# A change to a kernel

A Trainium2 kernel in Tile. Each change is traced through the code before it is run; then its result is given, and at the end why.

## The kernel

This version passes the check below. Parts that the changes do not touch are left out, as marked.

~~~python
import math
from contextlib import ExitStack
import concourse.bass as bass
import concourse.tile as tile
from concourse import mybir
from concourse.bass import ds
from concourse.masks import make_identity
from concourse._compat import with_exitstack
F32 = mybir.dt.float32
I32 = mybir.dt.int32
I16 = mybir.dt.int16
U8 = mybir.dt.uint8
BF16 = mybir.dt.bfloat16
AF = mybir.ActivationFunctionType
OP = mybir.AluOpType
AX = mybir.AxisListType
ENG = mybir.EngineType
PSUM = bass.MemoryType.PSUM
P = 128
S = 64
V = 32
V3 = 3 * V
D = S + V3
TB = 5
BG = 25
EG = BG * TB * P
BT = 3
EB = BT * P
W = 16
Q = 4
SB = 4 * BT
SIDE = SB
AHEAD = 5 * SB
NF = 4
MARGIN = 128
NO = 16
NWT = 224
NPR = 2 * S + 3 * V3
ROWS = 4 * W
ROW = 4 * D
OFF_FIRST = 63
OFF_EVERY = 54
OFF_LEAD = 51
OFF_MARGIN = 2
LOT = 32
RAWS = 20
RAW_FIRST = 24
RAW_EVERY = 30
RAW_STEPS = [RAW_FIRST + RAW_EVERY * r for r in range(RAWS)]
RAW_TILES = (0, 1, 3, 4)
RAW_TILE0 = Q * RAW_FIRST
CYC = [(i, (i + 1) % 3, (i + 2) % 3) for i in range(3)]
PIECE = {k: n for n, k in enumerate(
# ... lines 54 to 76 left out
):
    nc = tc.nc
    N = x.shape[0]
    NT = attr.shape[1]
    NP = NT * P
    G = src.shape[0]
    GT = src.shape[2]
    TT = G * GT
    NB = -(-TT // BT)
    RATE = round(N / NB)
    assert NP >= N - 1 + W
    consts = ctx.enter_context(tc.tile_pool(name="consts", bufs=1))
    dram = ctx.enter_context(tc.tile_pool(name="dram", bufs=1, space=bass.MemoryType.DRAM))
    h_tab = dram.tile([N, D], F32, name="h_tab")
    NG = -(-NB // NO)
    bounds = dram.tile([1, NG * NO], I32, name="bounds")
    raw_tab = dram.tile([RAWS, P, Q * D], F32, name="raw_tab")
    of_tile = dram.tile([1, NB * BT], I32, name="of_tile")
    least = dram.tile([1, 1], I32, name="least")
# ... lines 96 to 98 left out
    rel = consts.tile([P, TT], I16, name="rel")
    rows = consts.tile([NG, NO], I32, name="rows")
    early = consts.tile([1, 1], F32, name="early")
    zero = consts.tile([P, 1], F32, name="zero")
    nc.vector.memset(zero, 0.0)
    ones = consts.tile([1, P], F32, name="ones")
    nc.vector.memset(ones, 1.0)
    again = consts.tile([1, 1], I32, name="again")
    redo = consts.tile([1, 1], I32, name="redo")
    loads = ctx.enter_context(tc.tile_pool(name="loads", bufs=2))
    ends = ctx.enter_context(ExitStack())
    ends_pool = ends.enter_context(tc.tile_pool(name="ends", bufs=1))
    def quads(halves):
        out = []
        for t in range(0, max(halves), 2):
            out.append([(half, u) for half in range(2) for u in range(t, t + 2) if u < halves[half]])
        return out
    CT = 2 * SIDE
    chunks = [(c, (SIDE, SIDE)) for c in range(0, TT - CT + 1, CT)]
    left = len(chunks) * CT
    if left < TT:
        assert BT <= TT - left < 2 * BT
        chunks.append((left, (BT, TT - left - BT)))
    def tile_of(c, half, u):
        return chunks[c][0] + u // BT * 2 * BT + half * BT + u % BT
    steps = []
    for c, (_, halves) in enumerate(chunks):
        for i, slots in enumerate(quads(halves)):
            steps.append((c, i, [(tile_of(c, half, u), half, u) for half, u in slots]))
    slot_of = {}
    for _, _, tiles in steps:
        for t, _, _ in tiles:
            slot_of[t] = len(slot_of)
    aheads = {}
    def ahead(t):
        a0 = t // AHEAD * AHEAD
        if a0 not in aheads:
            n = min(AHEAD, TT - a0)
            idx = loads.tile([P, AHEAD], I32, name="idx")
            eat = loads.tile([P, AHEAD, 4], F32, name="eat")
            k = 0
            while k < n:
                g, u = divmod(a0 + k, GT)
                m = min(n - k, GT - u)
# ... lines 143 to 148 left out
    def index(t):
        a0, idx, _ = ahead(t)
        return idx[:, t - a0:t - a0 + 1]
    def by_slots(out, of, n, f):
        m = n // SB
        for u in range(2 * BT if m else 0):
            o, i = out[:, u // 2 * Q + u % 2:u // 2 * Q + u % 2 + 1], of[:, u // BT * 2 * BT + u % BT:][:, :1]
            f(bass.AP(tensor=o.tensor, offset=o.offset,
                      ap=[o.ap[0], [SB * o.ap[1][0], m], [2 * o.ap[1][0], 2], *o.ap[2:]]),
              bass.AP(tensor=i.tensor, offset=i.offset,
                      ap=[i.ap[0], [SB * i.ap[1][0], m], [BT * i.ap[1][0], 2], *i.ap[2:]]),
              u // BT * 2, m)
        return m * SB
    ess = {}
    def load_chunk(c, queue=nc.sync):
        if c in ess:
            return
        t0, halves = chunks[c]
        es = ess[c] = loads.tile([2 * S, SIDE * P], F32, name="es")
        for half, n in enumerate(halves):
            to = es[half * S:(half + 1) * S]
            e0 = (t0 + half * BT) * P
            if n < BT:
                queue.dma_start(to[:, :n * P], es_t[:, e0:e0 + n * P])
# ... lines 173 to 179 left out
    ident = consts.tile([P, P], F32, name="ident")
    make_identity(nc, ident)
    iota_i = consts.tile([P, P], I32, name="iota_i")
    nc.gpsimd.iota(iota_i, pattern=[[1, P]], base=0, channel_multiplier=0)
    eps = consts.tile([P, 1], F32, name="eps")
    nc.vector.memset(eps, 1e-5)
    assert all(T % 6 == 0 for T in RAW_STEPS)
    raw_of = {T: r for r, T in enumerate(RAW_STEPS)}
    raw_cols = consts.tile([P, RAWS, 5], I32, name="raw_cols")
    lo_of = consts.tile([P, RAWS, 5], I32, name="lo_of")
    hi_of = consts.tile([P, RAWS, 5], I32, name="hi_of")
    iota_p = consts.tile([P, P], F32, name="iota_p")
    l1v = consts.tile([V3, V3], F32, name="l1v")
    nc.vector.memset(l1v, 0.0)
    def load_raw_columns(a, b):
        for r in range(a, b):
            t = steps[RAW_STEPS[r]][2][0][0]
            assert [u for u, _, _ in steps[RAW_STEPS[r]][2]] == [t + k for k in RAW_TILES]
            assert divmod(t, GT) == (r, RAW_TILE0 - 5 * r) and t + 5 <= (r + 1) * GT
        of = src[a][:, RAW_TILE0 - 5 * a:][:, :5]
        nc.sync.dma_start(raw_cols[:, a:b],
                          bass.AP(tensor=of.tensor, offset=of.offset,
                                  ap=[of.ap[0], [P * GT - 5, b - a], [1, 5]]))
    w1 = consts.tile([2 * S, 2 * S], F32, name="w1")
    nc.vector.memset(w1, 0.0)
    w2 = consts.tile([2 * S, NWT], F32, name="w2")
    l2 = consts.tile([P, 11, V3], F32, name="l2")
    nc.vector.memset(l2, 0.0)
    share = ends_pool.tile([1, NB], I32, name="share")
    nc.gpsimd.iota(share, pattern=[[RATE, NB]], base=0, channel_multiplier=0)
    row0 = ends_pool.tile([1, TT], I32, name="row0")
    bases_row = ends_pool.tile([1, NB], I32, name="bases_row")
    def load_bases():
        nc.vector.tensor_copy(bases_row, row0[:, :(NB - 1) * BT + 1:BT])
        nc.sync.dma_start(bounds[:, :NB], bases_row)
        even = NB // NO
        nc.sync.dma_start(rows[:even], bounds[0, :even * NO].rearrange("(g k) -> g k", k=NO))
        if even < NG:
            nc.sync.dma_start(rows[even:, :NB - even * NO], bounds[:, even * NO:NB])
    U = 4
    dt = ends_pool.tile([P, TT], I32, name="dt")
    lo = ends_pool.tile([P, NB], F32, name="lo")
    CH = 4 * U * P
    starts = list(range(0, N, CH))
    with tc.tile_pool(name="nodes", bufs=len(starts)) as nodes, tc.tile_pool(
        name="nodes_ps", bufs=6, space=PSUM
    ) as nps, tc.tile_pool(name="z_ps", bufs=2, space=PSUM) as zps:
        loaded = []
        def times(n, w):
            return bass.AP(tensor=w.tensor, offset=w.offset, ap=[[0, n], *w.ap])
        def load(c0):
            cn = min(CH, N - c0)
            quarters = 4 if cn == CH else 1
            assert quarters == 4 or cn <= U * P
            xa = nodes.tile([P, CH], F32, name="xa")
            nc.sync.dma_start(xa[:S, :cn], xs_t[:, c0:c0 + cn])
            nc.sync.dma_start(xa[S:, :cn], xv_t[:2 * V, c0:c0 + cn])
            xz = nodes.tile([P, U * P], F32, name="xz")
# ... lines 238 to 243 left out
        def load_maps():
            raw = ends_pool.tile([2 * S, NWT], F32, name="raw")
            for half in range(2):
                r = slice(half * S, (half + 1) * S)
                nc.sync.dma_start(w1[r, r], fc_w1)
            nc.sync.dma_start(raw, times(2, fc_w2))
            return raw
        def bases():
            base_f = ends_pool.tile([1, NB], F32, name="base_f")
            nc.vector.tensor_copy(base_f, bases_row)
            for b0 in range(0, NB, U * P):
                b1 = min(NB, b0 + U * P)
                ps = nps.tile([P, U, P], F32, name="hp").rearrange("p u c -> p (u c)")
                nc.tensor.matmul(ps[:, :b1 - b0], ones, base_f[:, b0:b1], start=True, stop=True)
                nc.scalar.copy(lo[:, b0:b1], ps[:, :b1 - b0])
            nc.vector.tensor_sub(share, bases_row, share)
            nc.vector.tensor_reduce(early, share, AX.X, OP.min)
            nc.vector.tensor_scalar(early, early, -float(MARGIN), None, op0=OP.is_lt)
        load_raw_columns(0, 4)
        at = consts.tile([P, NT], F32, name="at")
        nc.scalar.dma_start(at, attr)
        l1 = consts.tile([P, P], F32, name="l1")
        nc.vector.memset(l1, 0.0)
        l1z = consts.tile([P, P], F32, name="l1z")
        nc.vector.memset(l1z, 0.0)
        nc.scalar.dma_start(l1[:S, :S], lin1_ws)
        wv4 = ends_pool.tile([P, V], F32, name="wv4")
# ... lines 271 to 277 left out
        ath = consts.tile([P, NT], F32, name="ath")
# ... lines 279 to 289 left out
        def scale():
            for m, of, by in scales:
                nc.vector.tensor_scalar_mul(m, of, by)
            scales.clear()
        def gather_raw(r):
            rg = nodes.tile([P, Q, D], F32, name="raw_rows", bufs=10)
            for t, k in enumerate(RAW_TILES):
                nc.gpsimd.indirect_dma_start(
                    out=rg[:, t, :], out_offset=None, in_=x,
                    in_offset=bass.IndirectOffsetOnAxis(ap=raw_cols[:, r, k:k + 1], axis=0))
            nc.scalar.dma_start(raw_tab[r], rg.rearrange("p t d -> p (t d)"))
        raws = list(range(RAWS))
        for k, c0 in enumerate(starts):
# ... lines 303 to 306 left out
            ht = nodes.tile([P, 4 * U, D], F32, name="ht", bufs=3)
            nt = -(-cn // P)
            first = c0 // P
            full = cn // P
            for t0 in range(0, nt, U):
                ps = nps.tile([P, U, P], F32, name="hp")
                for t in range(t0, min(t0 + U, nt)):
                    n = min(P, cn - t * P)
                    nc.tensor.matmul(ps[:n, t - t0], xa[:, t * P:t * P + n], l1,
                                     start=True, stop=True)
                k = min(U, full - t0)
                nc.vector.tensor_mul(
                    ht[:, t0:t0 + k, :P], ps[:, :k],
                    at[:, first + t0:first + t0 + k, None].to_broadcast([P, k, P]))
                if t0 + k < nt <= t0 + U:
                    n = cn - full * P
                    nc.vector.tensor_scalar(ht[:n, full, :P], ps[:n, full - t0],
                                            at[:n, first + full:first + full + 1], None, op0=OP.mult)
            pz = zps.tile([P, U, 4, V], F32, name="pz")
# ... lines 326 to 344 left out
            if cn > full * P:
                nc.scalar.dma_start(h_tab[c0 + full * P:c0 + cn, :], ht[:n, full])
            for _ in range(3 if c0 < starts[-1] else len(raws)):
                gather_raw(raws.pop(0))
    for i in range(3):
# ... lines 350 to 360 left out
    scs = consts.tile([S, V3], F32, name="scs")
    nc.sync.dma_start(scs, sc_ws)
    scales.append((scs, scs, 1.0 / math.sqrt(S)))
    scv = consts.tile([V3, V3], F32, name="scv")
    nc.vector.memset(scv, 0.0)
    wv3 = ends_pool.tile([V3, V], F32, name="wv3")
# ... lines 367 to 372 left out
    for w, name in ((lin2_ws, "w2s"), (lin2_wv, "w2v")):
        n = w.shape[0] // V
        of_l2[name] = ends_pool.tile([P, n, w.shape[1]], F32, name=name)
        for a in range(4):
# ... lines 377 to 388 left out
    for to, part, pieces, w, r0, c0, by in maps:
        for k, piece in enumerate(pieces):
            four, at_p = divmod(PIECE[piece], 4)
            m = terms.setdefault((to, part, four), len(terms))
            at_r = at_p * V
            r = l2[at_r:at_r + V, m, c0:c0 + w.shape[1]]
            of = of_l2["w2s" if w is lin2_ws else "w2v"]
            scales.append((r, of[at_r:at_r + V, r0 // V + k], by))
    assert len(terms) == 11
    def relative(out, of, b0, m):
        l = lo[:, b0:b0 + 1]
        nc.vector.tensor_tensor(
            out, of, bass.AP(tensor=l.tensor, offset=l.offset,
                             ap=[l.ap[0], [4 * l.ap[1][0], m], [l.ap[1][0], 2]]), op=OP.subtract)
# ... lines 403 to 408 left out
    sums = ctx.enter_context(tc.tile_pool(name="sums", bufs=1))
    acc = sums.tile([V3, 2, NP], F32, name="acc")
    ZP = 16
    assert NP % ZP == 0
    def clear(k):
        c = slice(k * (NP // ZP), (k + 1) * (NP // ZP))
        nc.scalar.copy(acc[:, :, c], zero[:V3, :, None].to_broadcast([V3, 2, NP // ZP]))
    def hidden(pool, psum, es, halves, t0, n):
        ph = psum.tile([2 * S, Q * P], F32, name="ph", tag="misc")
        hid = pool.tile([2 * S, Q * P], F32, name="hid")
        ends = [max(0, min(n, m - t0)) for m in halves]
        assert ends[0] >= ends[1]
        for k, c0, c1 in ((2 * S, 0, ends[1]), (S, ends[1], ends[0])):
            if c1 > c0:
                c = slice(c0 * P, c1 * P)
                nc.tensor.matmul(ph[:k, c], w1[:k, :k], es[:k, t0 * P + c0 * P:t0 * P + c1 * P],
                                 start=True, stop=True)
                nc.scalar.activation(hid[:k, c], ph[:k, c], AF.Silu, scale=1.0 / math.sqrt(64))
        return hid
    def gather(pool, idx):
        hg = pool.tile([P, Q, D], F32, name="hg")
        for t, i in enumerate(idx):
            nc.gpsimd.indirect_dma_start(
                out=hg[:, t, :], out_offset=None, in_=h_tab,
                in_offset=bass.IndirectOffsetOnAxis(ap=i, axis=0))
        return hg
    def weights(psum, hid, slots):
        pw = psum.tile([P, Q, 256], F32, name="pw")
        n = len(slots)
        for t in sorted(range(n), key=lambda t: (slots[t][1], slots[t][0])):
            half, c = slots[t]
            r = slice(half * S, (half + 1) * S)
            nc.tensor.matmul(pw[:, t, :NWT], hid[r, c * P:(c + 1) * P], w2[r],
                             start=True, stop=True)
        return pw
    def products(pool, pw, hg, n, between=None):
        pr = pool.tile([P, Q, NPR], F32, name="pr", bufs=3)
# ... lines 446 to 453 left out
            between.pop(0)()
        for k, first in enumerate(("D0", "C0", "B0")):
            first = PIECE[first] * V
            nc.vector.tensor_mul(
                pr[:, :n, first:first + V3].rearrange("p t (i c) -> p t i c", i=3),
                pw[:, :n, None, 2 * S + k * V:2 * S + (k + 1) * V].to_broadcast([P, n, 3, V]),
                hg[:, :n, S:].rearrange("p t (i c) -> p t i c", i=3))
            if between:
                between.pop(0)()
        return pr
    def select(pool, r, e):
        oh = pool.tile([P, W], F32, name="oh")
        nc.vector.tensor_tensor(oh, r.to_broadcast([P, W]), iota, op=OP.is_equal)
        sel = pool.tile([P, 1, 4, W], F32, name="sel1")
        nc.vector.tensor_mul(sel, oh[:, None, None, :].to_broadcast([P, 1, 4, W]),
                             e[:, None, :, None].to_broadcast([P, 1, 4, W]))
        return sel
    sorted_eat = {}
    def by_slot(t):
        a0, _, eat = ahead(t)
        if a0 not in sorted_eat:
            n = min(AHEAD, TT - a0)
            eas = loads.tile([P, AHEAD, 4], F32, name="eas")
            m = by_slots(eas, eat, n, lambda o, i, b0, m: nc.scalar.copy(o, i))
            for k in range(m, n):
                o = slot_of[a0 + k] - a0
                nc.scalar.copy(eas[:, o], eat[:, k])
            sorted_eat[a0] = eas
        return sorted_eat[a0]
    def one_hot(pw, tiles):
        n = len(tiles)
        t0 = slot_of[tiles[0][0]]
        oh = pw[:, :n, NWT:NWT + W]
        nc.vector.tensor_tensor(oh, rel[:, t0:t0 + n, None].to_broadcast([P, n, W]),
                                iota[:, None, :].to_broadcast([P, n, W]), op=OP.is_equal)
        return oh
    def select_quad(pool, oh, tiles, by=None):
        n = len(tiles)
        u = slot_of[tiles[0][0]] % AHEAD
        e = by_slot(tiles[0][0])[:, u:u + n]
        if by is not None:
            scaled = pool.tile([P, Q, 4], F32, name="scaled", bufs=1)
            nc.vector.tensor_mul(scaled, e, by[:, :, None].to_broadcast([P, Q, 4]))
            e = scaled
        sel = pool.tile([P, Q, 4, W], F32, name="sel", bufs=3)
        nc.vector.tensor_mul(
            sel[:, :n], oh[:, :, None, :].to_broadcast([P, n, 4, W]),
            e[:, :, :, None].to_broadcast([P, n, 4, W]))
        return sel
    def add_tile(pa, half, sel, t, pr, start, stop):
        nc.tensor.matmul(pa[half * ROWS:(half + 1) * ROWS, :NPR],
                         sel[:, t].rearrange("p k w -> p (k w)"), pr, start=start, stop=stop)
    def turned(psum, sa, tt, t3, b, n):
        pt = psum.tile([P, 512], F32, name="pt", tag="misc")
        k = n * ROWS
        for four in range(4):
            c = min(P, NPR - four * P)
            nc.tensor.transpose(pt[:c, four * P:four * P + k], sa[:k, four * P:four * P + c],
                                ident[:k, :k])
        by = pt.rearrange("c (f b k n) -> c f k b n", f=4, b=2, k=4)
        nc.scalar.copy(tt[:, :6, b:b + n].rearrange("c (f k) b n -> c f k b n", f=2),
                       by[:, :2, 1:, :n])
        nc.scalar.copy(tt[:, 6, b:b + n], by[:, 2, 0, :n])
        nc.scalar.copy(t3[:, b:b + n], by[:V, 3, 0, :n])
    def second(pool, psum, tt, t3, nb):
        po = psum.tile([V3, 2, NO, W], F32, name="po", tag="misc")
        for k, to in enumerate("sv"):
            of = [key for key in terms if key[0] == to]
            for n, (_, part, four) in enumerate(of):
                assert part and four < 2 or not part and four >= 2
                a, b = (tt[:, four * 3 + part - 1 if part else 6], P) if four < 3 else (t3, V)
                nc.tensor.matmul(po[:, k, :nb], l2[:b, terms[to, part, four]], a[:, :nb],
                                 start=(n == 0), stop=(n == len(of) - 1))
        os = pool.tile([V3, 2, NO, W], F32, name="os", bufs=1)
        nc.scalar.copy(os[:, :, :nb], po[:, :, :nb])
        return os
    def add(base, os, b):
        window = acc[:, :, ds(base, W)]
        nc.vector.tensor_add(window, window, os[:, :, b])
    def finish(fin, psum, t0, nt, p, most=NF):
        whole = nt if p == P else nt - 1
        xt = fin.tile([P, most, D], F32, name="xt", bufs=2)
        held = []
        if whole < nt:
            nc.vector.memset(xt[:, whole], 0.0)
        parts = [(slice(t0 * P, (t0 + whole) * P), slice(0, whole), P)] if whole else []
        if whole < nt:
            parts.append((slice((t0 + whole) * P, (t0 + whole) * P + p), slice(whole, nt), p))
        for nodes_of, k, n in parts:
            nc.sync.dma_start(xt[:n, k], x[nodes_of, :].rearrange("(t p) d -> p t d", p=n))
        def turn(k):
            if not held:
                held.extend(fin.tile([P, most, *shape], F32, name=name) for name, shape in (
                    ("sg", [V3]), ("y", [D]), ("st", [6]), ("mv", [2]), ("rs", [])))
            sg, y = held[:2]
            c = (t0 + k) * P
            half = ath[:, t0 + k:t0 + k + 1]
            pp = psum.tile([P, 2, V3], F32, name="pp", tag="misc")
            for m in range(2):
                nc.tensor.transpose(pp[:, m], acc[:, m, c:c + P], ident[:V3, :V3])
            nc.scalar.activation(sg[:, k], pp[:, 0], AF.Tanh, scale=half)
            nc.scalar.activation(sg[:, k], sg[:, k], AF.Identity, scale=half, bias=half)
            def rest():
                nc.vector.tensor_mul(y[:, k, :S], pp[:, 0, :S], sg[:, k, :S])
                nc.vector.tensor_mul(
                    y[:, k, S:].rearrange("p (c i) -> p i c", i=3),
                    pp[:, 1].rearrange("p (i c) -> p i c", i=3),
                    sg[:, k, None, S:].to_broadcast([P, 3, V]))
            return rest
        def residual():
            y = held[1]
            nc.vector.tensor_add(y[:, :nt], y[:, :nt], xt[:, :nt])
        def moments():
            _, y, st, mv, _ = held
            for k in range(nt):
                nc.vector.bn_stats(st[:, k], y[:, k])
            for k in range(nt):
                nc.vector.bn_aggr(mv[:, k], st[:, k])
        def root():
            mv, rs = held[3:]
            nc.scalar.activation(rs[:, :nt], mv[:, :nt, 1], AF.Sqrt, bias=eps)
        def norm():
            _, y, _, mv, rs = held
            nc.vector.reciprocal(rs[:, :nt], rs[:, :nt])
            for k in range(nt):
                nc.vector.tensor_scalar(y[:, k], y[:, k], mv[:, k, 0:1], rs[:, k:k + 1],
                                        op0=OP.subtract, op1=OP.mult)
        def store():
            y = held[1]
            for nodes_of, k, n in parts:
                nc.sync.dma_start(out[nodes_of, :].rearrange("(t p) d -> p t d", p=n), y[:n, k])
        return [lambda k=k: turn(k) for k in range(nt)] + [
            residual, moments, root, norm, lambda: None, lambda: None, store]
    tiles_of_nodes = -(-N // P)
    LAST = 2
    END = len(steps) - 5
    jobs = [(t, min(NF, tiles_of_nodes - LAST - t), P)
            for t in range(0, tiles_of_nodes - LAST, NF)]
    last_job = (tiles_of_nodes - LAST, LAST, N - (tiles_of_nodes - 1) * P)
    with tc.tile_pool(
        name="fin", bufs=1
    ) as fin, tc.tile_pool(
        name="late", bufs=2
    ) as late, tc.tile_pool(name="edge", bufs=2) as edge, tc.tile_pool(
        name="deep", bufs=4
    ) as deep, tc.tile_pool(name="off", bufs=1) as off_pool, tc.tile_pool(name="raw", bufs=1) as raw_pool, tc.tile_pool(name="pw_ps", bufs=2, space=PSUM) as pw_ps, tc.tile_pool(
        name="pa_ps", bufs=2, space=PSUM
    ) as pa_ps, tc.tile_pool(name="misc_ps", bufs=2, space=PSUM) as misc_ps:
        hids = {}
        def farthest(pool):
            far = pool.tile([P, 2], F32, name="far", bufs=1)
            def of(k, op):
                nc.vector.tensor_reduce(far[:, k:k + 1], rel, AX.X, op)
            def both():
                nc.vector.tensor_scalar(far[:, 0:1], far[:, 0:1], -float(W - 1), None, op0=OP.add)
                nc.vector.tensor_scalar(far[:, 1:2], far[:, 1:2], -1.0, None, op0=OP.mult)
                nc.vector.tensor_tensor(far[:, 0:1], far[:, 0:1], far[:, 1:2], op=OP.max)
                pf = misc_ps.tile([1, P], F32, name="pf", tag="misc")
                nc.tensor.transpose(pf, far[:, 0:1], ident)
                out = pool.tile([1, 1], F32, name="out_of", bufs=1)
                nc.vector.tensor_reduce(out, pf, AX.X, OP.max)
                nc.vector.tensor_scalar(again, out, 0.0, float(G), op0=OP.is_gt, op1=OP.mult)
                nc.vector.tensor_scalar(out, out, 0.0, None, op0=OP.is_gt)
                nc.vector.tensor_tensor(redo, early, out, op=OP.max)
            return {20: lambda: of(0, OP.max), 22: lambda: of(1, OP.min), 24: both}
        def fetch(n):
            if n + 12 < len(steps):
                for t, _, _ in steps[n + 12][2]:
                    ahead(t)
            if n + 6 < len(steps):
                c, i, _ = steps[n + 6]
                if i == 0:
                    load_chunk(c)
        class Off:
            def __init__(self):
                self.steps = list(range(OFF_FIRST, len(steps) - 12, OFF_EVERY))
                self.of = {}
                self.todo = []
                self.flat = h_tab.bitcast(U8).rearrange("n d -> (n d)")
            def begin(self, T):
                cols = loads.tile([P, Q], I32, name="cols")
                k = 0
                tiles = [t for t, _, _ in steps[T][2]]
                assert len(tiles) == Q
                while k < Q:
                    g, u = divmod(tiles[k], GT)
                    m = 1
                    while k + m < Q and tiles[k + m] == tiles[k] + m and u + m < GT:
                        m += 1
                    nc.sync.dma_start(cols[:, k:k + m], src[g][:, u:u + m])
                    k += m
                return cols
            def turn(self, cols):
                at_byte = loads.tile([P, Q], F32, name="at_byte", bufs=1)
                nc.vector.tensor_scalar(at_byte, cols, float(ROW), None, op0=OP.mult)
                pl = misc_ps.tile([Q, P], F32, name="pl", tag="misc")
                nc.tensor.transpose(pl, at_byte, ident)
                line = off_pool.tile([Q, P], I32, name="line", bufs=2)
                nc.vector.tensor_copy(line, pl)
                return line
            def fetch(self, T, line):
                hs = off_pool.tile([P, Q, D], F32, name="hs")
                self.of[T] = hs
                todo = []
                def lot(k, p0):
                    _, values = nc.values_load_multi_w_load_instructions(
                        line[k:k + 1, p0:p0 + LOT], engines=[ENG.SP], min_val=0,
                        max_val=(N - 1) * ROW, skip_runtime_bounds_check_because=
                        "every entry of src is the index of a node")
                    for j, v in enumerate(values):
                        nc.sync.dma_start(
                            hs[p0 + j:p0 + j + 1, k].bitcast(U8),
                            self.flat[ds(v, ROW)].rearrange("(o d) -> o d", o=1))
                        yield
                def every():
                    for k in range(Q):
                        for p0 in range(0, P, LOT):
                            yield from lot(k, p0)
                return every()
            def rows(self, n):
                return self.of.pop(n)
            def step(self, n):
                for T in self.steps:
                    if n == T - OFF_LEAD - 4:
                        self.cols = self.begin(T)
                    if n == T - OFF_LEAD - 1:
                        self.line = self.turn(self.cols)
                    if n == T - OFF_LEAD:
                        self.todo.append((T, self.fetch(T, self.line), [0]))
                if self.todo:
                    T, every, done = self.todo[0]
                    of = OFF_LEAD - OFF_MARGIN
                    upto = min(Q * P, -(-Q * P * (n + 1 - T + OFF_LEAD) // of))
                    while done[0] < upto:
                        next(every)
                        done[0] += 1
                    if done[0] == Q * P:
                        assert next(every, None) is None
                        self.todo.pop(0)
        turned_rows = {}
        attrs = {}
        def fetch_raw(n):
            if n + 8 in raw_of:
                T = n + 8
                rg = raw_pool.tile([P, Q, D], F32, name="rg", tag="rows", bufs=1)
                nc.sync.dma_start(rg.rearrange("p t d -> p (t d)"), raw_tab[raw_of[T]])
                attrs[T] = [rg]
        def raw_stage(T, k):
            r = raw_of[T]
            def flat():
                return raw_pool.tile([P, Q * P], F32, name="flat", bufs=2)
            def source(of, wide):
                o = of[:, r]
                return bass.AP(tensor=o.tensor, offset=o.offset,
                               ap=[o.ap[0], [3 * o.ap[1][0], 2], [o.ap[1][0], 2], [0, wide]])
            def row(wide):
                return iota_p[:, None, None, :wide].to_broadcast([P, 2, 2, wide])
            if k == 6:
                is_lo = flat()
                nc.vector.tensor_tensor(is_lo.rearrange("p (a b c) -> p a b c", a=2, b=2),
                                        row(P), source(lo_of, P), op=OP.is_equal)
                pt = misc_ps.tile([P, Q * P], F32, name="plo", tag="misc")
                for t in range(Q):
                    nc.tensor.transpose(pt[:, t * P:(t + 1) * P], is_lo[:, t * P:(t + 1) * P],
                                        ident)
                by_lo = flat()
                nc.scalar.copy(by_lo, pt)
                attrs[T].append(by_lo)
            elif k == 5:
                by_lo = attrs[T].pop()
                pat = misc_ps.tile([P, Q, P], F32, name="pat", tag="misc")
                for t in range(Q):
                    nc.tensor.matmul(pat[:, t, :NT], by_lo[:, t * P:(t + 1) * P], at,
                                     start=True, stop=True)
                is_hi = flat()[:, :Q * NT]
                nc.vector.tensor_tensor(is_hi.rearrange("p (a b c) -> p a b c", a=2, b=2),
                                        row(NT), source(hi_of, NT), op=OP.is_equal)
                is_hi = is_hi.rearrange("p (t c) -> p t c", t=Q)
                nc.vector.tensor_mul(is_hi, is_hi, pat[:, :, :NT])
                ae = raw_pool.tile([P, Q], F32, name="ae", bufs=1)
                nc.vector.tensor_reduce(ae, is_hi, AX.X, OP.add)
                attrs[T].append(ae)
            elif k in (4, 3):
# ... lines 737 to 739 left out
                pt = misc_ps.tile([P, Q * P], F32, name="prt", tag="misc")
                for t in range(Q):
                    nc.tensor.transpose(pt[:m, t * P:(t + 1) * P], rg[:, t, c], ident)
                xt = flat()
                nc.scalar.copy(xt[:m], pt[:m])
                attrs[T].append(xt)
            elif k in (2, 1):
                if k == 2:
                    turned_rows[T] = raw_pool.tile([P, Q, D], F32, name="hr", tag="rows", bufs=1)
# ... lines 749 to 751 left out
                ph = misc_ps.tile([P, Q, m], F32, name="prh", tag="misc")
# ... lines 753 to 756 left out
        def raw_stages(n):
            for k in (6, 5, 4, 3, 2, 1):
                if n + k in raw_of:
                    raw_stage(n + k, k)
        def hide(n):
            if n >= len(steps):
                return
            c, i, _ = steps[n]
            if i % 2:
                return
            load_chunk(c)
            hids[c, i // 2] = hidden(edge, misc_ps, ess[c], chunks[c][1], 2 * i, 4)
        CHN = 500
        def self_connection(c0):
            cn = min(CHN, N - c0)
            xs = loads.tile([S, CHN], F32, name="xs2", bufs=1)
            nc.sync.dma_start(xs[:, :cn], xs_t[:, c0:c0 + cn])
            xv = loads.tile([V3, CHN], F32, name="xv2", bufs=1)
            nc.sync.dma_start(xv[:, :cn], xv_t[:, c0:c0 + cn])
            def part(k, w, t):
                p = misc_ps.tile([V3, CHN], F32, name="psc", tag="misc")
                nc.tensor.matmul(p[:, :cn], w, t[:, :cn], start=True, stop=True)
                return lambda: nc.vector.tensor_add(acc[:, k, c0:c0 + cn], acc[:, k, c0:c0 + cn],
                                                    p[:, :cn])
            return [lambda: part(0, scs, xs), lambda: part(1, scv, xv)]
        pas = {}
        tts = {}
        turns = []
        maps_due, turns_due, adds = [], [], []
        def due(queue, n):
            out = []
            while queue and queue[0][0] <= n:
                out.append(queue.pop(0)[1:])
            return out
        def close(j, n):
            sa = late.tile([P, NPR], F32, name="sa")
            nc.scalar.copy(sa, pas.pop(j)[:, :NPR])
            turns_due.append((n + (2 if n < END else 1), j, sa))
        def turn_blocks(n, j, sa):
            if not turns:
                tts[0] = late.tile([P, 7, NO, W], F32, name="tt", bufs=1)
                tts[1] = late.tile([V, NO, W], F32, name="t3", bufs=1)
            turned(misc_ps, sa, tts[0], tts[1], len(turns), 2)
            turns.extend((2 * j, 2 * j + 1))
            if len(turns) == NO or NB - 2 * j - 2 in (26, 16, 6, 0):
                done = list(turns)
                turns.clear()
                maps_due.append((n + 1, done))
        def output(n, blocks):
            while adds:
                for a in add_up(adds[0][0]):
                    add(*a)
            os = second(late, misc_ps, tts[0], tts[1], len(blocks))
            at_base = {}
            run = sorted(blocks)
            while run:
                m = 1
                while m < len(run) and run[m] == run[0] + m and run[m] % NO:
                    m += 1
                _, values = nc.values_load_multi_w_load_instructions(
                    rows[run[0] // NO:run[0] // NO + 1, run[0] % NO:run[0] % NO + m], engines=[ENG.DVE], min_val=0, max_val=N - 1,
                    skip_runtime_bounds_check_because="every entry of dst is the index of a node")
                at_base.update(zip(run[:m], values))
                run = run[m:]
            adds.extend((n + (2 if n < END else 1), b, os, k, at_base[b]) for k, b in enumerate(blocks))
        assert NB % 2 == 0
        ended = set()
        def sum_up(n, tiles, pr, sel):
            for slot, (t, half, _) in sorted(enumerate(tiles), key=lambda k: (k[1][2], k[1][1])):
                b, m = divmod(t, BT)
                j = b // 2
                assert b % 2 == half
                if j not in pas and m == 0:
                    pas[j] = pa_ps.tile([P, 512], F32, name="pa")
                stop = m == BT - 1 or t == TT - 1
                add_tile(pas[j], half, sel, slot, pr[:, slot], start=(m == 0), stop=stop)
                if stop:
                    ended.add(b)
                    if {2 * j, 2 * j + 1} <= ended:
                        close(j, n)
        def add_up(n):
            if not adds or adds[0][0] > n:
                return []
            _, b, os, k, base = adds.pop(0)
            waiting.discard(b)
            return [(base, os, k)]
        waiting = set(range(NB))
        to_do = list(jobs)
        turning, doing = [], []
        def begin():
            if to_do and not turning and not doing:
                t, nt, p = to_do[0]
                end = (t + nt - 1) * P + p
                if not waiting or min(waiting) * RATE >= end + MARGIN:
                    job = finish(fin, misc_ps, *to_do.pop(0))
                    turning.extend(job[:nt])
                    doing.extend(job[nt:])
        with tc.manual_schedule(
            engines={ENG.PE, ENG.DVE, ENG.Activation, ENG.Pool, ENG.SP}):
            load_chunk(0)
            for n in range(12):
                for t, _, _ in steps[n][2]:
                    ahead(t)
            load_chunk(1)
            hide(0)
            waits = []
            pieces = list(range(0, N, CHN))
            products_due = []
            checks = farthest(late)
            off = Off()
            assert not set(off.steps) & set(raw_of)
            for n, (c, i, tiles) in enumerate(steps):
                if 2 <= n < 2 + ZP // 2:
                    for k in range(2):
                        clear(2 * (n - 2) + k)
                if n in checks:
                    checks[n]()
                fetch(n)
                fetch_raw(n)
                off.step(n)
                hg = (off.rows(n) if n in off.steps
                      else turned_rows.pop(n) if n in raw_of
                      else gather(deep, [index(t) for t, _, _ in tiles]))
                pw = weights(pw_ps, hids[c, i // 2], [(half, u - i // 2 * 4) for _, half, u in tiles])
                rest = turning.pop(0)() if turning else None
                step_on = not rest and doing.pop(0) if doing and not turning and not rest else None
                oh = one_hot(pw, tiles)
                pr = products(edge, pw, hg, len(tiles), [lambda: None, rest or (lambda: None)])
                sel = select_quad(edge, oh, tiles, attrs.pop(n)[1] if n in raw_of else None)
                for _ in range(2 if n < END else NO):
                    for a in add_up(n):
                        add(*a)
                if step_on:
                    step_on()
                begin()
                waits.append((tiles, pr, sel))
                while len(waits) > (2 if n < END else 1):
                    sum_up(n, *waits.pop(0))
                hide(n + 2)
                raw_stages(n)
                if n < END:
                    for blocks, in due(maps_due, n):
                        output(n, blocks)
                for j, sa in due(turns_due, n):
                    turn_blocks(n, j, sa)
                if n >= END:
                    for blocks, in due(maps_due, n + 1):
                        output(n, blocks)
                if products_due:
                    products_due.pop(0)()()
                if n % 30 == 13 and pieces:
                    products_due.extend([lambda: (lambda: None)] * 3 + self_connection(pieces.pop(0)))
            assert not pieces and not products_due
            last_steps = finish(fin, misc_ps, *last_job, most=LAST)
            n = len(steps)
            while waits:
                sum_up(n, *waits.pop(0))
            while turning or doing or to_do:
                for f in turning:
                    f()()
                for f in doing:
                    f()
                turning.clear()
                doing.clear()
                begin()
                assert turning or not to_do
            while turns_due or maps_due:
                n += 1
                for j, sa in due(turns_due, n):
                    turn_blocks(n, j, sa)
                for blocks, in due(maps_due, n + 1):
                    output(n, blocks)
            assert len(adds) <= NO
            while adds:
                for a in add_up(n + 2):
                    add(*a)
            for f in last_steps[:LAST]:
                f()()
            for f in last_steps[LAST:]:
                f()
        n_redo = nc.values_load(redo[0:1, 0:1], min_val=0, max_val=1)
        with tc.For_i(0, n_redo, 1):
            n_again = nc.values_load(again[0:1, 0:1], min_val=0, max_val=G)
            for t in range(BT):
                nc.sync.dma_start(of_tile[0].rearrange("(b t) -> b t", t=BT)[:, t:t + 1],
                                  bounds[0, :NB, None])
            with tc.For_i(0, n_again, 1) as g, tc.For_i(0, GT, 1) as k:
                t = g * GT + k
                idx = loads.tile([P, 1], I32, name="idx1", bufs=1)
                nc.sync.dma_start(idx, src[ds(g, 1), :, ds(k, 1)].rearrange("o p t -> p (o t)"))
                eat = loads.tile([P, 4], F32, name="eat1", bufs=1)
                nc.sync.dma_start(eat, ea[ds(g, 1), :, ds(k, 1)].rearrange("o p t k -> p (o t k)"))
                base0 = loads.tile([P, 1], I32, name="base1", bufs=1)
                nc.sync.dma_start(base0, of_tile[0:1, ds(t, 1)].to_broadcast([P, 1]))
                to = loads.tile([P, 1], I32, name="to1", bufs=1)
                nc.sync.dma_start(to, dst[:, ds(t, 1)])
                line = loads.tile([1, P], I32, name="line1", bufs=1)
                with nc.allow_non_contiguous_dma(reason="one tile's destinations"):
                    nc.sync.dma_start(line, dst[:, ds(t, 1)].rearrange("p o -> o p"))
                ends = loads.tile([1, 2], I32, name="ends1", bufs=1)
                for k, op in enumerate((OP.min, OP.max)):
                    nc.vector.tensor_reduce(ends[:, k:k + 1], line, AX.X, op)
                nc.sync.dma_start(least, ends[:, 0:1])
                low = loads.tile([P, 1], I32, name="low1", bufs=1)
                nc.sync.dma_start(low, least.to_broadcast([P, 1]))
                es = loads.tile([2 * S, SIDE * P], F32, name="es")
                nc.sync.dma_start(es[:S, :P], es_t[:, ds(t * P, P)])
                hid = hidden(edge, misc_ps, es, (1, 0), 0, 1)
                hg = gather(deep, [idx])
                pr = products(edge, weights(pw_ps, hid, [(0, 0)]), hg, 1)
                r = edge.tile([P, 1], F32, name="r", bufs=1)
                had = edge.tile([P, 2], F32, name="had", bufs=1)
                nc.vector.tensor_tensor(r, to, base0, op=OP.subtract)
                nc.vector.tensor_scalar(had[:, 0:1], r, 0.0, None, op0=OP.is_ge)
                nc.vector.tensor_scalar(had[:, 1:2], r, float(W), float(2 * NP), op0=OP.is_lt,
                                        op1=OP.mult)
                nc.vector.tensor_mul(had[:, 0:1], had[:, 0:1], had[:, 1:2])
                nc.vector.tensor_tensor(r, to, low, op=OP.subtract)
                nc.vector.tensor_add(r, r, had[:, 0:1])
                first = nc.values_load(ends[0:1, 0:1], min_val=0, max_val=N - 1)
                last = nc.values_load(ends[0:1, 1:2], min_val=0, max_val=N - 1)
                with tc.For_i(first, last + 1, W) as base:
                    base = nc.s_assert_within(
                        base, 0, N - 1, skip_runtime_bounds_check_because="it is at most `last`")
                    pa = pa_ps.tile([P, 512], F32, name="pa")
                    sel = select(late, r, eat)
                    add_tile(pa, 0, sel, 0, pr[:, 0], start=True, stop=True)
                    sa = late.tile([P, NPR], F32, name="sa")
                    nc.scalar.copy(sa[:ROWS], pa[:ROWS, :NPR])
                    tt = late.tile([P, 7, NO, W], F32, name="tt", bufs=1)
                    t3 = late.tile([V, NO, W], F32, name="t3", bufs=1)
                    turned(misc_ps, sa, tt, t3, 0, 1)
                    add(base, second(late, misc_ps, tt, t3, 1), 0)
                    nc.vector.tensor_scalar_add(r, r, -float(W))
            for pool, job, most in [(fin, job, NF) for job in jobs] + [(fin, last_job, LAST)]:
                job_steps = finish(pool, misc_ps, *job, most=most)
                for f in job_steps[:job[1]]:
                    f()()
                for f in job_steps[job[1]:]:
                    f()
_WEIGHTS = ["lin1_ws", "lin1_wv", "fc_w1", "fc_w2", "sc_ws", "sc_wv", "lin2_ws", "lin2_wv"]
def kernel(**inputs):
    import numpy as _np
    import concourse.bacc as _bacc
    import concourse.tile as _tile
    from concourse import mybir as _mybir
    from concourse.bass_utils import run_bass_kernel_spmd as _run
    def given(name):
        return _np.asarray(inputs[name])
    x, src, dst = given("x"), given("src"), given("dst")
    n, e = x.shape[0], src.shape[0]
    nt = -(-(n - 1 + W) // P)
    attr = _np.zeros(nt * P, x.dtype)
    attr[:n] = given("node_vec1")[:, 0]
    tiles = BG * TB
    laid = {
        "x": x,
        "xs_t": x[:, :S].T,
        "xv_t": x[:, S:].reshape(n, V, 3).transpose(2, 1, 0).reshape(V3, n),
        "attr": attr.reshape(nt, P).T,
        "src": src.reshape(-1, tiles, P).transpose(0, 2, 1),
        "dst": dst.reshape(-1, P).T,
# ... lines 1019 to 1025 left out
    for name, a in laid.items():
        a = _np.ascontiguousarray(a)
        arrays[f"in_{name}_dram"] = a
        args.append(nc.dram_tensor(f"in_{name}_dram", a.shape, _mybir.dt.from_np(a.dtype),
                                   kind="ExternalInput").ap())
    args.append(nc.dram_tensor("out_0_dram", x.shape, F32, kind="ExternalOutput").ap())
# ... lines 1032 to 1036 left out
~~~

## The check

Each version is built for the chip and then run in the instruction-level simulator with its race detector on. The run must end, and the outputs must be finite and agree with the reference within bounds. A version can fail by a data race, a semaphore race, a deadlock, NaN or inf, wrong values, a read of memory that it has not written, or a refusal by the build. The simulator fills memory that was never written with NaN and refuses most reads of bytes that still belong to an earlier tile. Tile gives a tile its slot at its first write; tiles of one tag take their slots in the order in which the code first writes them, while other ready work may be reordered; a deadlock over slots is found when the kernel is built.

## Change 1, to the kernel above

~~~diff
--- before.py
+++ after.py
@@ -530,7 +530,7 @@
     def add(base, os, b):
         window = acc[:, :, ds(base, W)]
         nc.vector.tensor_add(window, window, os[:, :, b])
-    def finish(fin, psum, t0, nt, p, most=NF):
+    def finish(fin, psum, t0, nt, p, most=NF, spare=None):
         whole = nt if p == P else nt - 1
         xt = fin.tile([P, most, D], F32, name="xt", bufs=2)
         held = []
@@ -543,8 +543,14 @@
             nc.sync.dma_start(xt[:n, k], x[nodes_of, :].rearrange("(t p) d -> p t d", p=n))
         def turn(k):
             if not held:
-                held.extend(fin.tile([P, most, *shape], F32, name=name) for name, shape in (
-                    ("sg", [V3]), ("y", [D]), ("st", [6]), ("mv", [2]), ("rs", [])))
+                shapes = [("sg", [V3]), ("y", [D]), ("st", [6]), ("mv", [2]), ("rs", [])]
+                if spare:
+                    held.extend(spare[0].tile([P, most, *shape], F32, name="last_" + name, tag=tag,
+                                              bufs=bufs)
+                                for (name, shape), tag, bufs in zip(shapes, *spare[1:]))
+                shapes = shapes[len(held):]
+                held.extend(fin.tile([P, most, *shape], F32, name=name + "_last" * bool(spare))
+                            for name, shape in shapes)
             sg, y = held[:2]
             c = (t0 + k) * P
             half = ath[:, t0 + k:t0 + k + 1]
@@ -907,33 +913,33 @@
                 if n % 30 == 13 and pieces:
                     products_due.extend([lambda: (lambda: None)] * 3 + self_connection(pieces.pop(0)))
             assert not pieces and not products_due
-            last_steps = finish(fin, misc_ps, *last_job, most=LAST)
+            last_steps = finish(fin, misc_ps, *last_job, most=LAST,
+                                spare=(raw_pool, ("flat", "rows"), (2, 1)))
             n = len(steps)
             while waits:
                 sum_up(n, *waits.pop(0))
-            while turning or doing or to_do:
-                for f in turning:
-                    f()()
-                for f in doing:
-                    f()
-                turning.clear()
-                doing.clear()
-                begin()
-                assert turning or not to_do
-            while turns_due or maps_due:
+            assert not to_do and len(doing) == 7
+            for f in turning:
+                f()()
+            turning.clear()
+            while turns_due:
                 n += 1
                 for j, sa in due(turns_due, n):
                     turn_blocks(n, j, sa)
-                for blocks, in due(maps_due, n + 1):
-                    output(n, blocks)
-            assert len(adds) <= NO
+            for f in doing[:2]:
+                f()
+            for blocks, in due(maps_due, n + 1):
+                output(n, blocks)
+            assert len(adds) <= NO and not maps_due
             while adds:
                 for a in add_up(n + 2):
                     add(*a)
             for f in last_steps[:LAST]:
                 f()()
-            for f in last_steps[LAST:]:
+            last = last_steps[LAST:]
+            for f in (*last[:2], doing[2], last[2], *doing[3:], *last[3:]):
                 f()
+            doing.clear()
         n_redo = nc.values_load(redo[0:1, 0:1], min_val=0, max_val=1)
         with tc.For_i(0, n_redo, 1):
             n_again = nc.values_load(again[0:1, 0:1], min_val=0, max_val=G)
~~~

### Trace

1. Hunks, in order.
 - `finish` gains `spare=None`.
 - `turn`: with `spare`, the first two tiles (`sg`, `y`) come from `spare[0]` under given tags and `bufs`. `st`, `mv`, `rs` come from `fin` under names ending in `_last`.
 - The last job passes `spare=(raw_pool, ("flat", "rows"), (2, 1))`.
 - The drain loops are replaced: an assert on `to_do` and `doing`, leftover turns, all `turn_blocks`, `doing[:2]`, `output`, the adds, the last turns, then both jobs' closing stages interleaved.
 - PSUM tags, semaphores and shapes of existing tiles are not edited.

2. Tile construction. `zip(shapes, *spare[1:])` is `zip(shapes, ("flat","rows"), (2,1))`, so it yields two items: `(("sg",[96]),"flat",2)` and `(("y",[160]),"rows",1)`. `held` then has length 2, `shapes[2:]` leaves `st`, `mv`, `rs`, and `held` ends in the order sg, y, st, mv, rs. That is the order that `held[:2]`, `held[3:]` and the five-way unpackings expect. Without `spare`, `shapes[0:]` keeps all five, and `"_last" * False` is empty, so the redo loop's names are the old ones.

3. Sizes. `last_sg` is 2·96·4 = 768 B against a `flat` of 512·4 = 2048 B. `last_y` is 2·160·4 = 1280 B against a `rows` tile of 2560 B. The new `fin` tags need 48, 16 and 8 B per partition, about 128 B with padding. The whole SBUF total cannot be formed from the printed lines, and the growth is small. `flat()` gives only `name="flat"`; the added `tag="flat"` meets it if a name serves as the default tag. Were it not to, two slots of 768 B would be added, which changes space alone, not data.

4. Do the asserts hold? The shape must be inferred. `RAWS = 20` with one group per raw step needs G ≥ 20. `assert BT <= TT - left < 2 * BT` allows, among others, G = 20 and G = 25. `assert quarters == 4 or cn <= U * P` rules out N = 10000 (last chunk 1808). N = 12500 with G = 25 fits every printed constraint: last chunk 212, 25 pieces of 500, TT = 3125, NB = 1042, RATE = 12. The input sizes are not printed, so this is an inference. It gives 130 full chunks (780 steps) plus `(3, 2)`, which makes two quads: 782 steps, END = 777.

5. Jobs under those numbers: 98 node tiles, `range(0, 96, 4)`, so 24 jobs of 4 tiles; the last job is (96, 2, 84). Job 23 ends at 12288 and may begin when `min(waiting) * 12 >= 12416`, that is at 1035 or more. Blocks 1034 and 1035 end at step 776. At n = 777 the wait list shrinks to one, so steps 775 and 776 are both summed, and `close` sets turns due at 778. At 778 `NB - 2 * j - 2` is 6, `turn_blocks` flushes, and `output` runs with adds due at 779. At 779 up to NO adds run, the minimum of `waiting` becomes 1036, and `begin()` starts job 23; job 22's threshold (992) was met far earlier. Steps 780 and 781 pop two turns. `doing` is popped only when `turning` is empty and there is no `rest`, so it keeps seven entries. `to_do` is empty. The assert `not to_do and len(doing) == 7` holds, and two turns remain for `for f in turning`.

6. Drain of the sums. One wait entry is left, step 781. `sum_up(782, ...)` finishes block 1040; 1041 ended with step 780, holding tile TT-1. `close(520, 782)` makes the turn due at 783. Blocks 1036 to 1039 were already turned at 780 and 781 and sit in `turns`. In `while turns_due`, n becomes 783, the remainder is 0, and `maps_due` gets 784. `due(maps_due, n + 1)` with 784 takes it, so `not maps_due` holds. `adds` is empty before `output` and has six entries after, due at 784; `add_up(785)` releases them all. Does moving `output` out of the loop strand an entry? No: only this one flush is pending.

7. Does job 23 read `acc` columns that later adds still change? It transposes columns 11776 to 12287. The outstanding blocks are 1036 and up, with shares from 12432; the `early` test triggers the redo if a base lies more than 128 below its share, so on the normal path bases are at least 12304. The columns are disjoint, and Tile orders any accesses its tracker counts as overlapping. The last job's turns come after `while adds`, so they see every sum.

8. Two jobs live at once. Job 23 holds the single `fin` slots sg, y, st, mv, rs until `doing[6]` stores. The last job starts its turns before that. Could it wait for those slots while the code that frees them comes later in the manual order? It does not ask for them: sg and y are in `raw_pool`, the others under `st_last`, `mv_last`, `rs_last`. `xt` has `bufs=2`; job 23 holds one, the last job the other, which job 22's residual finished with long before.

9. Who last held the borrowed slots? The last raw step is 24 + 30·19 = 594. Its `flat` tiles are read in stages before step 594, and its `hr` under `rows` is read by `products` at 594. With `raw_steps` none later, the releases precede step 782. No later code takes `flat` or `rows`: the redo loop calls `finish` without `spare`. Parts of `raw_stage` are left out; the printed users all end there.

10. Are the borrowed bytes written before they are read? `turn(k)` for k = 0, 1 writes `sg[:, k]` whole by the Tanh, then `y[:, k, :S]` and `y[:, k, S:]`. `residual` reads `y[:, :2]` and `xt[:, :2]`; the memset of `xt[:, 1]` covers the rows beyond 84. `bn_stats` fills `st`, `bn_aggr` fills `mv`, root fills `rs`.

11. Closing order: last residual, last moments, `doing[2]` root, last root, then norm to store of job 23, then norm to store of the last job. `doing[:2]` ran earlier, so job 23's `mv` exists before its root. Each closure captures its own `held`, so the interleaving mixes no tiles. The PSUM tiles `pp` are each consumed by `f()()` immediately, so two `misc` slots suffice. New operands are SBUF tiles on the same engines as before, with the same dtypes.

12. Weighing. The riskiest new access is the last job's `y` in the single `rows` slot, closed by `RAW_STEPS` ending at 594 and the consumption by `turned_rows.pop(n)`. The residual risks are the exact count of seven in `doing`, which rests on inferred input sizes, and a small space growth. No fault was found; the forecast is a pass.

Verdict before the run: it passes the check (chance of passing: 91 in 100).

### Result

The version passed the check. It also gave the right result on a Trainium2 chip.

## Why change 1 passed

A near version deadlocked:

~~~text
DeadlockException: Deadlock detected!
Tile y_60737 (needed by I-60746, InstTensorTensor from kernel.py::557) is waiting for a slot of tag 'y' (without tag= or offset=, a tile's tag is its name) of pool 'fin' (bufs=1); all of that tag's slots are held by y_60589.
If the tiles on a line above must be live at the same time, raise bufs= for their tag or give some of them another tag.
  line 1031, in kernel: with _tile.TileContext(nc) as tc:
~~~

From that version to this one:

~~~diff
--- before.py
+++ after.py
@@ -531,5 +531,5 @@
         window = acc[:, :, ds(base, W)]
         nc.vector.tensor_add(window, window, os[:, :, b])
-    def finish(fin, psum, t0, nt, p, most=NF):
+    def finish(fin, psum, t0, nt, p, most=NF, spare=None):
         whole = nt if p == P else nt - 1
         xt = fin.tile([P, most, D], F32, name="xt", bufs=2)
@@ -544,6 +544,12 @@
         def turn(k):
             if not held:
-                held.extend(fin.tile([P, most, *shape], F32, name=name) for name, shape in (
-                    ("sg", [V3]), ("y", [D]), ("st", [6]), ("mv", [2]), ("rs", [])))
+                shapes = [("sg", [V3]), ("y", [D]), ("st", [6]), ("mv", [2]), ("rs", [])]
+                if spare:
+                    held.extend(spare[0].tile([P, most, *shape], F32, name="last_" + name, tag=tag,
+                                              bufs=bufs)
+                                for (name, shape), tag, bufs in zip(shapes, *spare[1:]))
+                shapes = shapes[len(held):]
+                held.extend(fin.tile([P, most, *shape], F32, name=name + "_last" * bool(spare))
+                            for name, shape in shapes)
             sg, y = held[:2]
             c = (t0 + k) * P
@@ -908,5 +914,6 @@
                     products_due.extend([lambda: (lambda: None)] * 3 + self_connection(pieces.pop(0)))
             assert not pieces and not products_due
-            last_steps = finish(fin, misc_ps, *last_job, most=LAST)
+            last_steps = finish(fin, misc_ps, *last_job, most=LAST,
+                                spare=(raw_pool, ("flat", "rows"), (2, 1)))
             n = len(steps)
             while waits:
~~~

The drain now runs the last job's turns while job 23 (the trace's inferred numbering) still holds its `y`. `for f in doing[:2]` has done only its residual and moments, and its `store` comes with `*doing[3:]`, after `for f in last_steps[:LAST]`. Under the fixed order of `tc.manual_schedule`, a last-job `y` drawn from the same one-slot tag would wait for a release that the code places later.

The near version did that. Its message says `y_60737`, needed by `I-60746` (an InstTensorTensor, likely the first `tensor_mul` into `y` in `rest`), waits for tag `y` of pool `fin` (bufs=1), held by `y_60589`. The rule comes from the message.

Here `zip(shapes, *spare[1:])` puts the last `y` in tag `rows` of `raw_pool`, free since raw step 594, and `name + "_last" * bool(spare)` gives `st`, `mv` and `rs` their own tags. `mv` needed this too: last moments writes it before job 23's `norm` reads its own (not run alone).

The kernel before the change was protected by `while turning or doing or to_do`, which finished job 23, store included, before the last turns.

The trace in hindsight. The forecast was right, and step 8 decided it by asking about exactly the slot wait that the near version's message reports. Step 8 is false in "holds the single `fin` slots sg, y, st, mv, rs until `doing[6]` stores": only `y` lasts until the store. `sg` is last read in `rest`, `st` by `bn_aggr` in `doing[1]`, `mv` and `rs` in `norm`, `doing[3]`. The conclusion stands. Steps 4 to 7 rest on guessed sizes; recounted, their 782 steps, threshold 1035, seven `doing` entries and six adds agree. The pass settles that the assert on `doing` holds and that the space fits. Step 9 leaned on left-out lines of `raw_stage`; the pass settles that the borrowed slots were free.

To carry over. When a drain is reordered so that two jobs overlap under a fixed schedule, find for each single-buffer tag the earlier job's last read and the later job's first write; where the write comes first in code order, check that the tiles have different tags or enough slots.
